# A change to a kernel

A Trainium2 kernel in Tile for eight cores. Each change is traced through the code before it is run; then its result is given, and at the end why.

## The inputs

From the reference program:

~~~python
kernel_name = 'mk_hybrid_d1_jaxref_r4_8af4b9'
~~~

The reference program's inputs, by name, type and shape, before any split over the cores:

~~~text
L0_attn_a_x: bfloat16 [16, 512, 256]
L0_attn_a_w_qkv: bfloat16 [768, 256]
L0_attn_a_w_out: bfloat16 [256, 256]
L0_attn_a_b_out: bfloat16 [256]
L0_attn_b_Wk: bfloat16 [256, 256]
L0_attn_b_bk: bfloat16 [256]
L0_attn_b_gk: bfloat16 [256]
L0_attn_b_betak: bfloat16 [256]
L0_attn_b_Wq: bfloat16 [256, 256]
L0_attn_b_bq: bfloat16 [256]
L0_attn_b_gq: bfloat16 [256]
L0_attn_b_betaq: bfloat16 [256]
L0_attn_b_Wv: bfloat16 [256, 256]
L0_attn_b_bv: bfloat16 [256]
L0_attn_b_gv: bfloat16 [256]
L0_attn_b_betav: bfloat16 [256]
L0_ffn_router_w: bfloat16 [256, 8]
L0_ffn_w1: bfloat16 [256, 1024]
L0_ffn_b1: bfloat16 [1024]
L0_ffn_w2: bfloat16 [1024, 256]
L0_ffn_b2: bfloat16 [256]
~~~

## The kernel

This version passes the check below. Lines that stand in the diff are not repeated here, as marked.

~~~python
import concourse.bass as bass
# ... lines 2 to 7 stand in the diff
ALU = mybir.AluOpType
AX = mybir.AxisListType
P = 128
B = 2
# ... lines 12 to 307 stand in the diff
        every = const.tile([P, 8, B * T * D], BF, name="every")
        with tc.collective(replica_groups=[list(range(8))], shared_outs=[every[:]], sems=1) as cc:
            (recv,) = cc.sems
            cc.remote_dma_broadcast_einops(every[:], mine[:], remote_sem=recv, repeat="R p f -> S p R f")
            cc.wait_inc(recv, 16, acquire=[every[:]])
        ov = out[:, :, :].rearrange("(r b) (t p) c -> p r b t c", r=8, p=P)
        for r in range(8):
            for b in range(B):
                eng = nc.sync if (r + b) % 2 == 0 else nc.scalar
                eng.dma_start(out=ov[:, r, b], in_=every[:, r, b * T * D:(b + 1) * T * D].rearrange("p (t c) -> p t c", t=T))
~~~

## The check

Each version is built for the chip and then run in the instruction-level simulator with its race detector on. The run must end, and the outputs must be finite and agree with the reference within bounds. A version can fail by a data race, a semaphore race, a deadlock, NaN or inf, wrong values, a read of memory that it has not written, or a refusal by the build. The simulator fills memory that was never written with NaN and refuses most reads of bytes that still belong to an earlier tile. Tile gives a tile its slot at its first write; tiles of one tag take their slots in the order in which the code first writes them, while other ready work may be reordered; a deadlock over slots is found when the kernel is built. The race detector takes semaphore waits and drains, with what follows from them, as order. Queue order serves between TensorE's matmuls and transposes, except in the row-tile case below; on another engine it does not order a compute instruction's write after an earlier compute instruction's read, whatever the distance. It also counts as data races, when nothing orders them, two engines on one PSUM bank and 32-partition quadrant, reads included; two matmuls from different row tiles of one tiling mode into one bank and quadrant; and two Pool instructions in which different Q7 cores both read or both write the same 16 partitions, the cores being counted from each operand's start partition. A wait on an engine's compute instruction covers its earlier compute instructions. Most reads of SBUF or PSUM bytes last written under another tensor's name are refused, padding included.

## Change 1, to the kernel above

~~~diff
--- before.py
+++ after.py
@@ -2,6 +2,7 @@
 import concourse.tile as tile
 from concourse import mybir
 from concourse.masks import make_identity
+from contextlib import ExitStack
 BF = mybir.dt.bfloat16
 F32 = mybir.dt.float32
 ACT = mybir.ActivationFunctionType
@@ -12,296 +13,392 @@
 T = 4
 D = 256
 F = 1024
+EPS = 1e-5
 def input_shard_spec():
     return {"L0_attn_a_x": (("core_a", "core_b", "hbm"), None, None)}
 def kernel(tc, ins, outs):
     nc = tc.nc
     I = {k.removeprefix("L0_"): v for k, v in ins.items()}
     out = outs[0]
-    from contextlib import ExitStack
+    V, S, G, PE = nc.vector, nc.scalar, nc.gpsimd, nc.tensor
+    gates, members = {}, {}
+    SETS = {0: "natural_log_exp_and_others", 1: "gelu_apprx_tanh_and_others",
+            2: "natural_log_exp_and_others", 3: "gelu_apprx_tanh_and_others"}
+    order = mybir.DependencyInfo(mybir.DependencyClass.NoSync, mybir.DependencyReason.DATA)
+    def after(a, b):
+        tc.add_manual_dep(a.ins, b.ins.name, order, reason="activation table order")
+    def phased(phase, inst):
+        if phase not in gates:
+            raise AssertionError(phase)
+        after(inst, gates[phase])
+        members.setdefault(phase, []).append(inst)
+        return inst
+    def open_phase(phase):
+        g = S.preload_act_table_set(SETS[phase])
+        for m in members.get(phase - 1, []):
+            after(g, m)
+        if phase - 1 in gates:
+            after(g, gates[phase - 1])
+        gates[phase] = g
     with ExitStack() as es:
         const = es.enter_context(tc.tile_pool(name="const", bufs=1))
         work = es.enter_context(tc.tile_pool(name="work", bufs=2))
-        psum = es.enter_context(tc.tile_pool(name="psum", bufs=3, space=bass.MemoryType.PSUM))
+        psum = es.enter_context(tc.tile_pool(name="psum", bufs=6, space=bass.MemoryType.PSUM))
         psumt = es.enter_context(tc.tile_pool(name="psumt", bufs=2, space=bass.MemoryType.PSUM))
-        V, S, G, PE = nc.vector, nc.scalar, nc.gpsimd, nc.tensor
+        def bank(name):
+            return psum.tile([P, 512], F32, tag="mm", name=name)
+        def tbank(name):
+            return psumt.tile([P, 1024], BF, tag="tr", name=name)
+        open_phase(0)
         x_t = [const.tile([P, T, D], BF, name=f"x{b}") for b in range(B)]
-        for b in range(B):
-            nc.sync.dma_start(out=x_t[b][:], in_=I["attn_a_x"][b].rearrange("(t p) c -> p t c", p=P))
         wq_nat = const.tile([P, 6, D], BF, name="wq_nat")
+        wo_nat = const.tile([P, 2, D], BF, name="wo_nat")
+        w1 = const.tile([P, 2, F], BF, name="w1")
+        w2 = const.tile([P, 8, D], BF, name="w2")
+        rw = const.tile([P, 2, 8], BF, name="rw")
+        wr = const.tile([P, 2, 3, D], BF, name="wr")
+        nc.sync.dma_start(out=x_t[0][:], in_=I["attn_a_x"][0].rearrange("(t p) c -> p t c", p=P))
         nc.scalar.dma_start(out=wq_nat[:], in_=I["attn_a_w_qkv"][:, :].rearrange("(j p) c -> p j c", p=P))
-        wo_nat = const.tile([P, 2, D], BF, name="wo_nat")
+        nc.sync.dma_start(out=x_t[1][:], in_=I["attn_a_x"][1].rearrange("(t p) c -> p t c", p=P))
         nc.scalar.dma_start(out=wo_nat[:], in_=I["attn_a_w_out"][:, :].rearrange("(j p) c -> p j c", p=P))
-        w1 = const.tile([P, 2, F], BF, name="w1")
+        nc.sync.dma_start(out=rw[:], in_=I["ffn_router_w"][:, :].rearrange("(j p) e -> p j e", p=P))
         nc.sync.dma_start(out=w1[:], in_=I["ffn_w1"][:, :].rearrange("(j p) f -> p j f", p=P))
-        w2 = const.tile([P, 8, D], BF, name="w2")
         nc.sync.dma_start(out=w2[:], in_=I["ffn_w2"][:, :].rearrange("(j p) c -> p j c", p=P))
-        rw = const.tile([P, 2, 8], BF, name="rw")
-        nc.sync.dma_start(out=rw[:], in_=I["ffn_router_w"][:, :].rearrange("(j p) e -> p j e", p=P))
-        wkqv = const.tile([P, 2, 768], BF, name="wkqv")
         for i, n in enumerate(("Wk", "Wq", "Wv")):
-            nc.sync.dma_start(out=wkqv[:, :, i * D:(i + 1) * D],
-                              in_=I[f"attn_b_{n}"][:, :].rearrange("(j p) d -> p j d", p=P))
-        vec = const.tile([16, P], BF, name="vec")
-        nc.gpsimd.dma_start(out=vec[0:8, :], in_=I["ffn_b1"][:].rearrange("(r c) -> r c", c=P))
-        for i, n in enumerate(("gk", "gq", "betak", "betaq")):
-            nc.gpsimd.dma_start(out=vec[8 + 2 * i:10 + 2 * i, :], in_=I[f"attn_b_{n}"][:].rearrange("(r c) -> r c", c=P))
-        brow = const.tile([1, 1024], BF, name="brow")
-        for i, n in enumerate(("attn_b_bk", "attn_b_bq", "attn_b_bv", "ffn_b2")):
-            nc.gpsimd.dma_start(out=brow[:, i * D:(i + 1) * D], in_=I[n][:].rearrange("(o c) -> o c", o=1))
-        rows = const.tile([P, 3, D], BF, name="rows")
-        for i, n in enumerate(("attn_a_b_out", "attn_b_gv", "attn_b_betav")):
-            nc.gpsimd.dma_start(out=rows[:, i, :], in_=I[n][:].rearrange("(o c) -> o c", o=1).partition_broadcast(P)
-                                if False else I[n][:].partition_broadcast(P))
+            nc.sync.dma_start(out=wr[:, :, i, :], in_=I[f"attn_b_{n}"][:, :].rearrange("(j p) d -> p j d", p=P))
         ident = const.tile([P, P], BF, name="ident")
         make_identity(nc, ident[:])
-        mask = const.tile([P, 8, 17], F32, name="mask")
+        rows = const.tile([P, 4, D], BF, name="rows")
+        R_BO, R_GV, R_BV, R_B2 = range(4)
+        vec = const.tile([16, P], BF, name="vec")
+        b3 = const.tile([3, D], BF, name="b3")
+        G.dma_start(out=rows[:, R_BO, :], in_=I["attn_a_b_out"][:].partition_broadcast(P))
+        mask = const.tile([P, 8, 16], F32, name="mask")
         V.memset(mask[:], 1.0)
         G.affine_select(out=mask[:], in_=mask[:], compare_op=ALU.is_ge, fill=0.0, base=0,
-                        pattern=[[-16, 8], [0, 17]], channel_multiplier=1)
+                        pattern=[[-16, 8], [0, 16]], channel_multiplier=1)
         G.affine_select(out=mask[:], in_=mask[:], compare_op=ALU.is_ge, fill=0.0, base=15,
-                        pattern=[[16, 8], [0, 17]], channel_multiplier=-1)
+                        pattern=[[16, 8], [0, 16]], channel_multiplier=-1)
+        def late_vectors():
+            G.dma_start(out=vec[0:8, :], in_=I["ffn_b1"][:].rearrange("(r c) -> r c", c=P))
+            G.dma_start(out=rows[:, R_B2, :], in_=I["ffn_b2"][:].partition_broadcast(P))
+            for i, n in enumerate(("gk", "gq", "betak")):
+                G.dma_start(out=vec[8 + 2 * i:10 + 2 * i, :],
+                            in_=I[f"attn_b_{n}"][:].rearrange("(r c) -> r c", c=P))
+            for i, n in enumerate(("bv", "bk", "bq")):
+                G.dma_start(out=b3[i:i + 1, :], in_=I[f"attn_b_{n}"][:].rearrange("(o c) -> o c", o=1))
+            G.dma_start(out=rows[:, R_GV, :], in_=I["attn_b_gv"][:].partition_broadcast(P))
+            G.dma_start(out=rows[:, R_BV, :], in_=I["attn_b_betav"][:].partition_broadcast(P))
         ones_row = const.tile([1, P], BF, name="ones_row")
         V.memset(ones_row[:], 1.0)
-        mhalf = const.tile([P, 16], F32, name="mhalf")
+        mhalf = const.tile([P, T], F32, name="mhalf")
         V.memset(mhalf[:], -0.5)
-        pv = psumt.tile([P, 1024], BF, tag="tr", name="pv")
-        PE.transpose(pv[:, 0:16], vec[:], ident[0:16, 0:16])
-        cvec = const.tile([P, 16], F32, name="cvec")
-        V.tensor_copy(cvec[:], pv[:, 0:16])
+        eps_c = const.tile([P, 1], F32, name="eps_c")
+        V.memset(eps_c[:], EPS)
+        avg = const.tile([P, P], BF, name="avg")
+        V.memset(avg[:], 1.0 / D)
+        va = [const.tile([P, T, 2, 129], BF, name=f"va{b}") for b in range(B)]
+        vb = [const.tile([P, T, 258], BF, name=f"vb{b}") for b in range(B)]
+        for b in range(B):
+            V.memset(va[b][:, :, :, 128:129], 1.0)
+            V.memset(vb[b][:, :, 256:258], 1.0)
         wqT = const.tile([P, 2, 768], BF, name="wqT")
         woT = const.tile([P, 2, D], BF, name="woT")
-        for j in range(2):
-            pt = psumt.tile([P, 1024], BF, tag="tr", name="pt")
-            for i in range(6):
-                PE.transpose(pt[:, i * P:(i + 1) * P], wq_nat[:, i, j * P:(j + 1) * P], ident[:])
-            S.copy(wqT[:, j, :], pt[:, 0:768])
-        pt = psumt.tile([P, 1024], BF, tag="tr", name="pt")
-        for j in range(2):
-            for i in range(2):
-                PE.transpose(pt[:, j * D + i * P:j * D + (i + 1) * P], wo_nat[:, i, j * P:(j + 1) * P], ident[:])
-        S.copy(woT[:].rearrange("p a b -> p (a b)"), pt[:, 0:512])
-        def rstd_of(mv, n, tag):
-            r = work.tile([P, n], F32, tag=f"rs{tag}", name=f"rs{tag}")
-            V.tensor_scalar(r[:], mv[:, :, 1], 1e-5, None, op0=ALU.add)
-            r2 = work.tile([P, n], F32, tag=f"rr{tag}", name=f"rr{tag}")
-            G.tensor_tensor(r2[:], r[:], mhalf[:, 0:n], op=ALU.pow)
-            return r2
-        def layernorm(x, tag):
-            mv = work.tile([P, T, 2], F32, tag="mv", name="mv")
-            for t in range(T):
-                st = work.tile([P, 6], F32, tag="st", name="st", bufs=6)
+        def prep_qkv():
+            for j in range(2):
+                pt = tbank("ptw")
+                for i in range(6):
+                    PE.transpose(pt[:, i * P:(i + 1) * P], wq_nat[:, i, j * P:(j + 1) * P], ident[:])
+                S.copy(wqT[:, j, :], pt[:, 0:768])
+        def prep_out():
+            pt = tbank("pto")
+            for j in range(2):
+                for i in range(2):
+                    PE.transpose(pt[:, j * D + i * P:j * D + (i + 1) * P], wo_nat[:, i, j * P:(j + 1) * P], ident[:])
+            S.copy(woT[:].rearrange("p a b -> p (a b)"), pt[:, 0:512])
+        cvec = const.tile([P, 20], F32, name="cvec")
+        gkq = const.tile([P, 2], F32, name="gkq")
+        bkq = const.tile([P, 2], F32, name="bkq")
+        wc = const.tile([P, 2, 3, D], BF, name="wc")
+        b3c = const.tile([3, D], BF, name="b3c")
+        def prep_b1():
+            pv = tbank("pv")
+            PE.transpose(pv[:, 0:16], vec[:], ident[0:16, 0:16])
+            V.tensor_copy(cvec[:, 0:14], pv[:, 0:14])
+        def prep_attn_b():
+            s = work.tile([P, 6], F32, tag="wsum", name="wsum")
+            wv6 = wr[:].rearrange("p j i d -> p (j i) d")
+            V.tensor_reduce(s[:], wv6, axis=AX.X, op=ALU.add)
+            m = work.tile([P, 6], F32, tag="wmean", name="wmean")
+            V.tensor_scalar(m[:], s[:], 1.0 / D, None, op0=ALU.mult)
+            wc6 = wc[:].rearrange("p j i d -> p (j i) d")
+            for k in range(6):
+                V.tensor_scalar(wc6[:, k, :], wv6[:, k, :], m[:, k:k + 1], None, op0=ALU.subtract)
+            sb = work.tile([3, 1], F32, tag="bsum", name="bsum")
+            V.tensor_reduce(sb[:], b3[:], axis=AX.X, op=ALU.add)
+            mb = work.tile([3, 1], F32, tag="bmean", name="bmean")
+            V.tensor_scalar(mb[:], sb[:], 1.0 / D, None, op0=ALU.mult)
+            V.tensor_scalar(b3c[:], b3[:], mb[:, 0:1], None, op0=ALU.subtract)
+            pv = tbank("pv3")
+            for j in range(2):
+                PE.transpose(pv[:, 4 * j:4 * j + 3], b3c[:, j * P:(j + 1) * P], ident[0:3, 0:3])
+            V.tensor_copy(cvec[:, 14:20].rearrange("p (j i) -> p j i", j=2),
+                          pv[:, 0:8].rearrange("p (j i) -> p j i", j=2)[:, :, 0:3])
+            V.tensor_tensor(gkq[:], cvec[:, 8:10], cvec[:, 10:12], op=ALU.mult)
+            V.tensor_tensor(bkq[:], cvec[:, 12:14], cvec[:, 10:12], op=ALU.mult)
+        def rstd_act(dst, src, n, phase, scale=1.0):
+            l = work.tile([P, n], F32, tag=f"ln{n}", name="lnv", bufs=3)
+            phased(phase, S.activation(l[:], src, ACT.Ln, bias=eps_c[:, 0:1], scale=scale))
+            phased(phase, S.activation(dst, l[:], ACT.Exp, scale=-0.5))
+        def layernorm(x, tag, phase=None):
+            mv = work.tile([P, T, 2], F32, tag="mv", name="mv", bufs=4)
+            for t in range(T):
+                st = work.tile([P, 6], F32, tag="st", name="st", bufs=8)
                 V.bn_stats(st[:], x[:, t, :])
                 V.bn_aggr(mv[:, t, :], st[:])
-            r = rstd_of(mv, T, "ln")
+            r = work.tile([P, T], F32, tag="rs", name="rs", bufs=4)
+            if phase is None:
+                ve = work.tile([P, T], F32, tag="ve", name="ve", bufs=4)
+                V.tensor_scalar(ve[:], mv[:, :, 1], EPS, None, op0=ALU.add)
+                G.tensor_tensor(r[:], ve[:], mhalf[:], op=ALU.pow)
+            else:
+                rstd_act(r[:], mv[:, :, 1], T, phase)
             xn = work.tile([P, T, D], BF, tag=f"xn{tag}", name="xn")
             for t in range(T):
                 V.tensor_scalar(xn[:, t, :], x[:, t, :], mv[:, t, 0:1], r[:, t:t + 1],
                                 op0=ALU.subtract, op1=ALU.mult)
             return xn
-        def transpose_tok(xn):
-            pt = psumt.tile([P, 2, T * P], BF, tag="tr", name="pt")
+        def transpose_tok(xn, eng):
+            pt = tbank("pt")
             for t in range(T):
                 for j in range(2):
-                    PE.transpose(pt[:, j, t * P:(t + 1) * P], xn[:, t, j * P:(j + 1) * P], ident[:])
-            xT = work.tile([P, 2, T * P], BF, tag="xT", name="xT", bufs=3)
-            V.tensor_copy(xT[:], pt[:])
+                    PE.transpose(pt[:, j * 512 + t * P:j * 512 + (t + 1) * P], xn[:, t, j * P:(j + 1) * P], ident[:])
+            xT = work.tile([P, 2, T * P], BF, tag="xT", name="xT", bufs=4)
+            flat = xT[:].rearrange("p j t -> p (j t)")
+            if eng is S:
+                S.copy(flat, pt[:])
+            else:
+                V.tensor_copy(flat, pt[:])
             return xT
-        vaug = [const.tile([P, T, 16, 17], BF, name=f"vaug{b}") for b in range(B)]
-        for b in range(B):
-            G.memset(vaug[b][:], 1.0)
-        vb = [const.tile([P, T, 258], BF, name=f"vb{b}") for b in range(B)]
-        for b in range(B):
-            G.memset(vb[b][:], 1.0)
         st_x = [x_t[b] for b in range(B)]
         def attn_a(b):
             x = st_x[b]
-            xn = layernorm(x, "a")
-            xT = transpose_tok(xn)
+            xn = layernorm(x, "a", 0)
+            xT = transpose_tok(xn, S)
             xb = work.tile([P, T, D], BF, tag="xb", name="xb")
-            G.tensor_tensor(xb[:], x[:], rows[:, 0:1, :].to_broadcast([P, T, D]), op=ALU.add)
-            pq = psum.tile([P, 2, 512], F32, tag="mm", name="pq")
+            G.tensor_tensor(xb[:], x[:], rows[:, R_BO:R_BO + 1, :].to_broadcast([P, T, D]), op=ALU.add)
+            k = work.tile([P, T, D], BF, tag="k", name="k")
+            for h in range(2):
+                pk, pv = bank("pk"), bank("pv")
+                for ps, lo in ((pk, 256), (pv, 512)):
+                    for u in range(2):
+                        t = 2 * h + u
+                        for j in range(2):
+                            PE.matmul(ps[:, u * D:(u + 1) * D], lhsT=xT[:, j, t * P:(t + 1) * P],
+                                      rhs=wqT[:, j, lo:lo + D], start=(j == 0), stop=(j == 1))
+                e = work.tile([P, 512], BF, tag="e", name="e", bufs=4)
+                phased(0, S.activation(e[:], pk[:], ACT.Exp))
+                e1 = work.tile([P, 512], BF, tag="e1", name="e1", bufs=4)
+                V.tensor_scalar(e1[:], e[:], 1.0, None, op0=ALU.min)
+                V.scalar_tensor_tensor(k[:, 2 * h:2 * h + 2, :].rearrange("p u c -> p (u c)"), in0=pk[:], scalar=1.0,
+                                       in1=e1[:], op0=ALU.add, op1=ALU.max)
+                S.copy(va[b][:, 2 * h:2 * h + 2, :, 0:128], pv[:].rearrange("p (u g c) -> p u g c", u=2, g=2))
+            qT = work.tile([P, 2, 512], BF, tag="qT", name="qT")
             for m in range(2):
+                pq = bank("pq")
                 for j in range(2):
-                    PE.matmul(pq[:, m, :], lhsT=wqT[:, j, m * P:(m + 1) * P], rhs=xT[:, j, :],
+                    PE.matmul(pq[:], lhsT=wqT[:, j, m * P:(m + 1) * P], rhs=xT[:, j, :],
                               start=(j == 0), stop=(j == 1))
-            e = work.tile([P, 2, 512], BF, tag="eq", name="eq")
-            S.activation(e[:], pq[:], ACT.Exp)
-            e1 = work.tile([P, 2, 512], BF, tag="e1", name="e1")
-            V.tensor_scalar(e1[:], e[:], 1.0, None, op0=ALU.min)
-            qT = work.tile([P, 2, 512], BF, tag="qT", name="qT")
-            V.scalar_tensor_tensor(qT[:], in0=pq[:], scalar=1.0, in1=e1[:], op0=ALU.add, op1=ALU.max)
-            k = work.tile([P, T, D], BF, tag="k", name="k")
-            for h in range(2):
-                pk = psum.tile([P, 2, 512], F32, tag="mm", name="pk")
-                for u in range(2):
-                    t = 2 * h + u
-                    for j in range(2):
-                        PE.matmul(pk[:, u, :], lhsT=xT[:, j, t * P:(t + 1) * P], rhs=wqT[:, j, 256:768],
-                                  start=(j == 0), stop=(j == 1))
-                ek = work.tile([P, 2, D], BF, tag="ek", name="ek")
-                S.activation(ek[:], pk[:, :, 0:D], ACT.Exp)
-                ek1 = work.tile([P, 2, D], BF, tag="ek1", name="ek1")
-                V.tensor_scalar(ek1[:], ek[:], 1.0, None, op0=ALU.min)
-                V.scalar_tensor_tensor(k[:, 2 * h:2 * h + 2, :], in0=pk[:, :, 0:D], scalar=1.0, in1=ek1[:],
-                                       op0=ALU.add, op1=ALU.max)
-                for u in range(2):
-                    S.copy(vaug[b][:, 2 * h + u, :, 0:16],
-                           pk[:, u, D:512].rearrange("p (h m) -> p h m", m=16))
-            pkv = psum.tile([P, 2, 512], F32, tag="mm", name="pkv")
+                e = work.tile([P, 512], BF, tag="e", name="e", bufs=4)
+                phased(0, S.activation(e[:], pq[:], ACT.Exp))
+                e1 = work.tile([P, 512], BF, tag="e1", name="e1", bufs=4)
+                V.tensor_scalar(e1[:], e[:], 1.0, None, op0=ALU.min)
+                V.scalar_tensor_tensor(qT[:, m, :], in0=pq[:], scalar=1.0, in1=e1[:], op0=ALU.add, op1=ALU.max)
+            pkv = bank("pkv")
             for g in range(2):
                 for t in range(T):
-                    PE.matmul(pkv[:, g, 0:136], lhsT=k[:, t, g * P:(g + 1) * P],
-                              rhs=vaug[b][:, t, 8 * g:8 * g + 8, :].rearrange("p h m -> p (h m)"),
+                    PE.matmul(pkv[:, g * 129:(g + 1) * 129], lhsT=k[:, t, g * P:(g + 1) * P], rhs=va[b][:, t, g, :],
                               start=(t == 0), stop=(t == T - 1))
-            kvbd = work.tile([P, 2, 136], BF, tag="kvbd", name="kvbd")
-            for g in range(2):
-                V.tensor_tensor(kvbd[:, g, :], pkv[:, g, 0:136], mask[:].rearrange("p h m -> p (h m)"), op=ALU.mult)
+            pkvv = pkv[:, 0:258].rearrange("p (g c) -> p g c", g=2)
+            kvbd = work.tile([P, 2, 128], BF, tag="kvbd", name="kvbd")
+            V.tensor_tensor(kvbd[:], pkvv[:, :, 0:128],
+                            mask[:].rearrange("p h m -> p (h m)").unsqueeze(1).to_broadcast([P, 2, 128]), op=ALU.mult)
+            ksbd = work.tile([P, 2, 8], BF, tag="ksbd", name="ksbd")
+            V.tensor_tensor(ksbd[:], pkvv[:, :, 128:129].to_broadcast([P, 2, 8]),
+                            mask[:, :, 0].unsqueeze(1).to_broadcast([P, 2, 8]), op=ALU.mult)
+            pd = bank("pd")
+            for t in range(T):
+                for g in range(2):
+                    PE.matmul(pd[:, t * 16 + g * 8:t * 16 + g * 8 + 8], lhsT=qT[:, g, t * P:(t + 1) * P],
+                              rhs=ksbd[:, g, :], start=True, stop=True)
+            den = work.tile([P, 64], F32, tag="den", name="den")
+            V.tensor_scalar(den[:], pd[:, 0:64], 1e-6, None, op0=ALU.add)
+            z = work.tile([P, 64], F32, tag="z", name="z")
+            V.reciprocal(z[:], den[:])
             at = work.tile([P, T, D], BF, tag="at", name="at")
             for h in range(2):
-                pn = psum.tile([P, 2, 512], F32, tag="mm", name="pn")
+                pn = bank("pn")
                 for u in range(2):
                     t = 2 * h + u
                     for g in range(2):
-                        PE.matmul(pn[:, u, g * 136:(g + 1) * 136], lhsT=qT[:, g, t * P:(t + 1) * P],
+                        PE.matmul(pn[:, u * D + g * P:u * D + (g + 1) * P], lhsT=qT[:, g, t * P:(t + 1) * P],
                                   rhs=kvbd[:, g, :], start=True, stop=True)
-                pnv = pn[:, :, 0:272].rearrange("p u (h m) -> p u h m", m=17)
-                den = work.tile([P, 2, 16], F32, tag="den", name="den")
-                V.tensor_scalar(den[:], pnv[:, :, :, 16], 1e-6, None, op0=ALU.add)
-                z = work.tile([P, 2, 16], F32, tag="z", name="z")
-                V.reciprocal(z[:], den[:])
-                V.tensor_tensor(at[:, 2 * h:2 * h + 2, :].rearrange("p u (h m) -> p u h m", m=16),
-                                pnv[:, :, :, 0:16], z[:].unsqueeze(3).to_broadcast([P, 2, 16, 16]), op=ALU.mult)
-            aT = transpose_tok(at)
+                V.tensor_tensor(at[:, 2 * h:2 * h + 2, :].rearrange("p u (h m) -> p (u h) m", m=16),
+                                pn[:].rearrange("p (a m) -> p a m", m=16),
+                                z[:, 32 * h:32 * h + 32].unsqueeze(2).to_broadcast([P, 32, 16]), op=ALU.mult)
+            aT = transpose_tok(at, S)
             x1 = work.tile([P, T, D], BF, tag="x1", name="x1")
-            po = psum.tile([P, T, D], F32, tag="mm", name="po")
+            for h in range(2):
+                po = bank("po")
+                for u in range(2):
+                    t = 2 * h + u
+                    for j in range(2):
+                        PE.matmul(po[:, u * D:(u + 1) * D], lhsT=aT[:, j, t * P:(t + 1) * P], rhs=woT[:, j, :],
+                                  start=(j == 0), stop=(j == 1))
+                V.tensor_tensor(x1[:, 2 * h:2 * h + 2, :].rearrange("p u c -> p (u c)"), po[:],
+                                xb[:, 2 * h:2 * h + 2, :].rearrange("p u c -> p (u c)"), op=ALU.add)
+            st_x[b] = x1
+        def ffn(b, tag, phase):
+            x = st_x[b]
+            xn = layernorm(x, "f", phase - 1 if b == 0 else None)
+            if phase not in gates:
+                open_phase(phase)
+            xT = transpose_tok(xn, V)
+            pr = bank("pr")
             for t in range(T):
                 for j in range(2):
-                    PE.matmul(po[:, t, :], lhsT=aT[:, j, t * P:(t + 1) * P], rhs=woT[:, j, :],
-                              start=(j == 0), stop=(j == 1))
-            V.tensor_tensor(x1[:], po[:], xb[:], op=ALU.add)
-            st_x[b] = x1
-        def ffn(b, tag):
-            x = st_x[b]
-            xn = layernorm(x, "f")
-            xT = transpose_tok(xn)
-            pr = psum.tile([P, T, 8], F32, tag="mm", name="pr")
-            for t in range(T):
-                for j in range(2):
-                    PE.matmul(pr[:, t, :], lhsT=xT[:, j, t * P:(t + 1) * P], rhs=rw[:, j, :],
+                    PE.matmul(pr[:, t * 8:(t + 1) * 8], lhsT=xT[:, j, t * P:(t + 1) * P], rhs=rw[:, j, :],
                               start=(j == 0), stop=(j == 1))
             top = work.tile([P, T, 8], F32, tag="top", name="top")
             for t in range(T):
-                V.max(top[:, t, :], pr[:, t, :])
+                V.max(top[:, t, :], pr[:, t * 8:(t + 1) * 8])
             dl = work.tile([P, 2, T], F32, tag="dl", name="dl")
-            V.tensor_tensor(dl[:, 0, :], top[:, :, 0], top[:, :, 1], op=ALU.subtract)
-            V.tensor_tensor(dl[:, 1, :], top[:, :, 1], top[:, :, 0], op=ALU.subtract)
+            G.tensor_tensor(dl[:, 0, :], top[:, :, 0], top[:, :, 1], op=ALU.subtract)
+            G.tensor_tensor(dl[:, 1, :], top[:, :, 1], top[:, :, 0], op=ALU.subtract)
             th = work.tile([P, 2, T], F32, tag="th", name="th")
-            S.activation(th[:], dl[:], ACT.Tanh, scale=0.5)
+            phased(phase, S.activation(th[:], dl[:], ACT.Tanh, scale=0.5))
             pw = work.tile([P, 2, T], F32, tag="pw", name="pw")
-            V.tensor_scalar(pw[:], th[:], 0.5, 0.5, op0=ALU.mult, op1=ALU.add)
+            G.tensor_scalar(pw[:], th[:], 0.5, 0.5, op0=ALU.mult, op1=ALU.add)
             sc = work.tile([P, T], F32, tag="sc", name="sc")
-            V.tensor_tensor(sc[:], pw[:, 0, :], pw[:, 1, :], op=ALU.add)
+            G.tensor_tensor(sc[:], pw[:, 0, :], pw[:, 1, :], op=ALU.add)
+            sb2 = work.tile([P, T, D], BF, tag="sb2", name="sb2")
+            G.tensor_tensor(sb2[:], rows[:, R_B2:R_B2 + 1, :].to_broadcast([P, T, D]),
+                            sc[:].unsqueeze(2).to_broadcast([P, T, D]), op=ALU.mult)
+            xs = work.tile([P, T, D], BF, tag="xs", name="xs")
+            G.tensor_tensor(xs[:], sb2[:], x[:], op=ALU.add)
             hT = work.tile([P, 8, 512], BF, tag="hT", name="hT")
-            for f2 in range(4):
-                ph = psum.tile([P, 2, 512], F32, tag="mm", name="ph")
-                for u in range(2):
-                    f = 2 * f2 + u
-                    for j in range(2):
-                        PE.matmul(ph[:, u, :], lhsT=w1[:, j, f * P:(f + 1) * P], rhs=xT[:, j, :],
-                                  start=(j == 0), stop=(j == 1))
-                    S.activation(hT[:, f, :], ph[:, u, :], ACT.Gelu_apprx_tanh, bias=cvec[:, f:f + 1])
+            for f in range(8):
+                ph = bank("ph")
+                for j in range(2):
+                    PE.matmul(ph[:], lhsT=w1[:, j, f * P:(f + 1) * P], rhs=xT[:, j, :],
+                              start=(j == 0), stop=(j == 1))
+                phased(phase, S.activation(hT[:, f, :], ph[:], ACT.Gelu_apprx_tanh, bias=cvec[:, f:f + 1]))
             x2 = work.tile([P, T, D], BF, tag="x2" + tag, name="x2")
             for h in range(2):
-                py = psum.tile([P, 2, 512], F32, tag="mm", name="py")
+                py = bank("py")
                 for u in range(2):
                     t = 2 * h + u
                     for f in range(8):
-                        PE.matmul(py[:, u, 0:D], lhsT=hT[:, f, t * P:(t + 1) * P], rhs=w2[:, f, :],
-                                  start=(f == 0), stop=False)
-                    PE.matmul(py[:, u, 0:D], lhsT=ones_row[:], rhs=brow[:, 768:1024], start=False, stop=True)
-                    V.scalar_tensor_tensor(x2[:, t, :], in0=py[:, u, 0:D], scalar=sc[:, t:t + 1], in1=x[:, t, :],
-                                           op0=ALU.mult, op1=ALU.add)
+                        PE.matmul(py[:, u * D:(u + 1) * D], lhsT=hT[:, f, t * P:(t + 1) * P], rhs=w2[:, f, :],
+                                  start=(f == 0), stop=(f == 7))
+                    V.scalar_tensor_tensor(x2[:, t, :], in0=py[:, u * D:(u + 1) * D], scalar=sc[:, t:t + 1],
+                                           in1=xs[:, t, :], op0=ALU.mult, op1=ALU.add)
             st_x[b] = x2
         def attn_b(b):
             x = st_x[b]
-            xn = layernorm(x, "b")
-            xT = transpose_tok(xn)
+            xn = layernorm(x, "b", None if b == 0 else 2)
+            xT = transpose_tok(xn, S)
+            p1 = work.tile([P, T, D], BF, tag="p1", name="p1")
+            G.tensor_tensor(p1[:], x[:], xn[:], op=ALU.add)
             pre = work.tile([P, T, D], BF, tag="pre", name="pre")
-            G.tensor_tensor(pre[:], x[:], xn[:], op=ALU.add)
-            y = work.tile([P, T, 768], BF, tag="y", name="y")
-            mv = work.tile([P, T, 3, 2], F32, tag="mvb", name="mvb")
-            for t in range(T):
-                py = psum.tile([P, 1024], F32, tag="mm", name="pyb")
-                for lo, hi in ((0, 512), (512, 768)):
-                    for j in range(2):
-                        PE.matmul(py[:, lo:hi], lhsT=xT[:, j, t * P:(t + 1) * P], rhs=wkqv[:, j, lo:hi],
-                                  start=(j == 0), stop=False)
-                    PE.matmul(py[:, lo:hi], lhsT=ones_row[:], rhs=brow[:, lo:hi], start=False, stop=True)
-                S.copy(y[:, t, :], py[:, 0:768])
-                for i in range(3):
-                    st = work.tile([P, 6], F32, tag="st", name="st", bufs=6)
-                    V.bn_stats(st[:], y[:, t, i * D:(i + 1) * D])
-                    V.bn_aggr(mv[:, t, i, :], st[:])
-            r = rstd_of(mv[:].rearrange("p t i s -> p (t i) s"), 12, "b")
-            yn = work.tile([P, T, 512], BF, tag="yn", name="yn")
-            v1 = work.tile([P, T, D], BF, tag="v1", name="v1")
-            for t in range(T):
-                for i in range(3):
-                    dst = yn[:, t, i * D:(i + 1) * D] if i < 2 else v1[:, t, :]
-                    V.tensor_scalar(dst, y[:, t, i * D:(i + 1) * D], mv[:, t, i, 0:1],
-                                    r[:, 3 * t + i:3 * t + i + 1], op0=ALU.subtract, op1=ALU.mult)
-            v2 = work.tile([P, T, D], BF, tag="v2", name="v2")
-            G.tensor_tensor(v2[:], v1[:], rows[:, 1:2, :].to_broadcast([P, T, D]), op=ALU.mult)
-            G.tensor_tensor(vb[b][:, :, 0:D], v2[:], rows[:, 2:3, :].to_broadcast([P, T, D]), op=ALU.add)
+            G.tensor_tensor(pre[:], p1[:], rows[:, R_BV:R_BV + 1, :].to_broadcast([P, T, D]), op=ALU.add)
             kq = work.tile([P, 2, 2, 512], BF, tag="kq", name="kq")
             for i in range(2):
-                pt = psumt.tile([P, 2, T * P], BF, tag="tr", name="pt")
-                for t in range(T):
+                pp = []
+                sq = work.tile([P, 2, 512], BF, tag="sq", name="sq")
+                for m in range(2):
+                    ps = bank("pkq")
                     for j in range(2):
-                        PE.transpose(pt[:, j, t * P:(t + 1) * P], yn[:, t, i * D + j * P:i * D + (j + 1) * P], ident[:])
-                for j in range(2):
-                    V.tensor_scalar(kq[:, i, j, :], pt[:, j, :], cvec[:, 8 + 2 * i + j:9 + 2 * i + j],
-                                    cvec[:, 12 + 2 * i + j:13 + 2 * i + j], op0=ALU.mult, op1=ALU.add)
+                        PE.matmul(ps[:], lhsT=wc[:, j, i, m * P:(m + 1) * P], rhs=xT[:, j, :],
+                                  start=(j == 0), stop=(j == 1))
+                    S.activation(sq[:, m, :], ps[:], ACT.Square, bias=cvec[:, 15 + 3 * m + i:16 + 3 * m + i])
+                    pp.append(ps)
+                pss = bank("pss")
+                for m in range(2):
+                    PE.matmul(pss[:], lhsT=avg[:], rhs=sq[:, m, :], start=(m == 0), stop=(m == 1))
+                rb = work.tile([P, 512], F32, tag="rb", name="rb")
+                rstd_act(rb[:], pss[:], 512, 2)
+                for m in range(2):
+                    bias = cvec[:, 15 + 3 * m + i:16 + 3 * m + i]
+                    if i == 1:
+                        V.scalar_tensor_tensor(kq[:, 1, m, :], in0=pp[m][:], scalar=bias, in1=rb[:],
+                                               op0=ALU.add, op1=ALU.mult)
+                    else:
+                        k1 = work.tile([P, 512], F32, tag="k1", name="k1")
+                        V.scalar_tensor_tensor(k1[:], in0=pp[m][:], scalar=bias, in1=rb[:],
+                                               op0=ALU.add, op1=ALU.mult)
+                        V.tensor_scalar(kq[:, 0, m, :], k1[:], gkq[:, m:m + 1], bkq[:, m:m + 1],
+                                        op0=ALU.mult, op1=ALU.add)
+            for h in range(2):
+                pv = bank("pvb")
+                ss = work.tile([P, 2], F32, tag="ss", name="ss")
+                for u in range(2):
+                    t = 2 * h + u
+                    for j in range(2):
+                        PE.matmul(pv[:, u * D:(u + 1) * D], lhsT=xT[:, j, t * P:(t + 1) * P], rhs=wc[:, j, 2, :],
+                                  start=(j == 0), stop=False)
+                    PE.matmul(pv[:, u * D:(u + 1) * D], lhsT=ones_row[:], rhs=b3c[0:1, :], start=False, stop=True)
+                for u in range(2):
+                    junk = work.tile([P, D], BF, tag="junk", name="junk")
+                    S.activation(junk[:], pv[:, u * D:(u + 1) * D], ACT.Square, accum_out=ss[:, u:u + 1])
+                rv = work.tile([P, 2], F32, tag="rv", name="rv")
+                rstd_act(rv[:], ss[:], 2, 2, scale=1.0 / D)
+                for u in range(2):
+                    V.scalar_tensor_tensor(vb[b][:, 2 * h + u, 0:D], in0=pv[:, u * D:(u + 1) * D], scalar=rv[:, u:u + 1],
+                                           in1=rows[:, R_GV, :], op0=ALU.mult, op1=ALU.mult)
             x3 = work.tile([P, T, D], BF, tag="x3", name="x3")
             nm = work.tile([P, T], F32, tag="nm", name="nm")
-            for h in range(2):
-                ps = psum.tile([P, 2, 512], F32, tag="mm", name="ps")
+            ri = work.tile([P, T], F32, tag="ri", name="ri")
+            for h in range(2):
                 pr = work.tile([P, 2, 512], BF, tag="pr", name="prb")
                 for u in range(2):
                     t = 2 * h + u
+                    ps = bank("psc")
                     for j in range(2):
-                        PE.matmul(ps[:, u, :], lhsT=kq[:, 0, j, t * P:(t + 1) * P], rhs=kq[:, 1, j, :],
+                        PE.matmul(ps[:], lhsT=kq[:, 0, j, t * P:(t + 1) * P], rhs=kq[:, 1, j, :],
                                   start=(j == 0), stop=(j == 1))
-                V.tensor_reduce(nm[:, 2 * h:2 * h + 2], ps[:], axis=AX.X, op=ALU.max, negate=True)
-                for u in range(2):
-                    S.activation(pr[:, u, :], ps[:, u, :], ACT.Exp, bias=nm[:, 2 * h + u:2 * h + u + 1])
-                pt = psumt.tile([P, 2, T, P], BF, tag="tr", name="ptp")
+                    V.tensor_reduce(nm[:, t:t + 1], ps[:], axis=AX.X, op=ALU.max, negate=True)
+                    phased(2, S.activation(pr[:, u, :], ps[:], ACT.Exp, bias=nm[:, t:t + 1]))
+                pt = tbank("ptp")
                 for u in range(2):
                     for L in range(T):
-                        PE.transpose(pt[:, u, L, :], pr[:, u, L * P:(L + 1) * P], ident[:])
+                        PE.transpose(pt[:, u * 512 + L * P:u * 512 + (L + 1) * P], pr[:, u, L * P:(L + 1) * P], ident[:])
                 pT = work.tile([P, 2, T, P], BF, tag="pT", name="pT")
-                V.tensor_copy(pT[:], pt[:])
-                pav = psum.tile([P, 2, 512], F32, tag="mm", name="pav")
-                for u in range(2):
+                V.tensor_copy(pT[:].rearrange("p u l t -> p (u l t)"), pt[:])
+                for u in range(2):
+                    t = 2 * h + u
+                    pav = bank("pav")
                     for L in range(T):
-                        PE.matmul(pav[:, u, 0:257], lhsT=pT[:, u, L, :], rhs=vb[b][:, L, 0:257],
+                        PE.matmul(pav[:, 0:257], lhsT=pT[:, u, L, :], rhs=vb[b][:, L, 0:257],
                                   start=(L == 0), stop=(L == T - 1))
-                ri = work.tile([P, 2], F32, tag="ri", name="ri")
-                V.reciprocal(ri[:], pav[:, :, 256])
-                for u in range(2):
-                    t = 2 * h + u
-                    V.scalar_tensor_tensor(x3[:, t, :], in0=pav[:, u, 0:D], scalar=ri[:, u:u + 1], in1=pre[:, t, :],
+                    V.reciprocal(ri[:, t:t + 1], pav[:, 256:257])
+                    V.scalar_tensor_tensor(x3[:, t, :], in0=pav[:, 0:D], scalar=ri[:, t:t + 1], in1=pre[:, t, :],
                                            op0=ALU.mult, op1=ALU.add)
             st_x[b] = x3
-        for b in range(B):
-            attn_a(b)
-        for b in range(B):
-            ffn(b, "m")
-        for b in range(B):
-            attn_b(b)
-        for b in range(B):
-            ffn(b, "o")
+        prep_qkv()
+        prep_out()
+        attn_a(0)
+        late_vectors()
+        attn_a(1)
+        prep_b1()
+        ffn(0, "m", 1)
+        prep_attn_b()
+        ffn(1, "m", 1)
+        open_phase(2)
+        attn_b(0)
+        attn_b(1)
+        ffn(0, "o", 3)
+        ffn(1, "o", 3)
         mine = const.tile([P, B * T * D], BF, name="mine")
         for b in range(B):
             G.tensor_copy(mine[:, b * T * D:(b + 1) * T * D], st_x[b][:].rearrange("p t c -> p (t c)"))
~~~

### Trace

1. Hunks in order.
 - Imports: `ExitStack` moves up and `EPS` is added.
 - Phases: gates from `S.preload_act_table_set`, with NoSync edges from `after`.
 - PSUM: `psum` goes to bufs=6 with one-bank tiles (tag `mm`); `psumt` stays at 2 (tag `tr`).
 - Loads: `wkqv` becomes `wr`; `brow` goes; `rows` has 4 rows; `b3` [3, D] is new; `vec` is still [16, P], but its loader `late_vectors` names three vectors where there were four. `mask` is 16 wide.
 - New constants: `eps_c`, `avg`, `va`, `wc`, `b3c`, `gkq`, `bkq`; `cvec` is [P, 20].
 - attn_a: denominators go to a bank `pd`, with `ksbd`.
 - ffn: `sb2` and `xs` on Pool, eight one-bank `ph`.
 - attn_b: mean-free weights, `sq`, `pss`, `rb`, and `betav` folded into `pre`.
 - Call order: the prep functions are interleaved with the layers.

2. PSUM space. `bank` is 512 × 4 = 2048 B and `tbank` is 1024 × 2 = 2048 B, so 6 + 2 = 8 banks, all that exist. It fits exactly.

3. SBUF space, padded to 32 B per partition.
 - Const: x 4096, wq_nat 3072, wo_nat 1024, w1 4096, w2 4096, rw 32, wr 3072, ident 256, rows 2048, vec 256, b3 512, mask 512, ones_row 256, mhalf and eps_c 64, avg 256, va 4160, vb 4160, wqT 3072, woT 1024, cvec, gkq and bkq 160, wc 3072, b3c 512, every 32768, mine 4096. Sum 76672.
 - Work, large tags: xna, xnf, xnb 12288; xT 8192; xb, k, e, e1, qT 20480; kvbd 1024; at, x1, sb2, xs 16384; hT 16384; x2m, x2o, p1, pre 16384; kq 8192; sq, rb, k1 12288; junk 1024; x3, pr, pT 12288; ln512 6144. Sum 131072. Small tags add about 2944, giving 134016.
 - Total 210688 against about 208 KiB. About 2,100 B remain, so the printed tiles fit.

4. Slot order. Can the gates close a cycle with six `mm` slots? In attn_a, `pk` and `pv` live together, then `pq`, `pkv`, `pd` and `pn` follow; in attn_b two `pkq` and one `pss` live together. At most three are needed at once in code order. Every `after` edge runs to an instruction the code has already traced: `open_phase(1)` in `ffn(0, ...)` follows both attn_a calls and the phase-0 layernorm, and `open_phase(3)` follows both attn_b calls. Tiles that live across layers (`x1`, `x2m`, `x3`, `x2o`) number two per tag, which equals bufs=2. With all edges pointing backward, no cycle appears.

5. Phases and tables. The `phased` calls use 0 (Ln, Exp), 1 (Tanh, Gelu), 2 (Ln, Exp) and 3. `ffn(1, "m", 1)` takes the Pool `pow` path because `phase - 1 if b == 0 else None` gives None. `attn_b(0)` does too. In `attn_b` the `Square` and `rstd_act` calls come after `open_phase(2)`. Square is not phased; the Trainium skill's page on ScalarE activation LUTs says cheap functions appear in every set and that the back end puts a load before activations needing one, so this gives no wrong value.

6. attn_a indices. `va[b]` columns 0:128 are written by `S.copy`, column 128 by `V.memset(va[b][:, :, :, 128:129], 1.0)`; `pkv` writes 0:129 and 129:258. The read `pkvv` is 0:258, all written. `pd` writes t*16 + g*8 + 0..7: 0..7 first, 56..63 last, and `pd[:, 0:64]` is read. The head order g*8+h per t matches `z[:, 32*h:32*h+32]`, since two tokens of 16 heads make 32. Accumulation groups in one bank run to the end one at a time.

7. attn_b indices. `b3` rows are bv, bk, bq. `prep_attn_b` puts them at cvec 14 + 3j + i, so bk lies at 15 + 3j and bq at 16 + 3j; the bias `15 + 3 * m + i` with i=0 for k and 1 for q agrees. `b3c[0:1, :]` is bv at partition 0, as is `ones_row`. The copy of `pv[:, 0:8]` takes only `[:, :, 0:3]`, so columns 3 and 7 are not read. Dropping betaq: the term k·betaq is constant along the softmaxed columns, so it cancels. Folding betav into `pre` holds because the rows of the softmax sum to one. The algebra is right.

8. Does anything read all of `vec`? The tile is `vec = const.tile([16, P], BF, name="vec")`. Its writers are `vec[0:8, :]` and `vec[8 + 2 * i:10 + 2 * i, :]` over `("gk", "gq", "betak")`:
 - i=0 gives rows 8:10.
 - i=1 gives rows 10:12.
 - i=2 gives rows 12:14.

 Rows 14 and 15 formerly held betaq; that fourth trip is gone, and no memset of `vec` is printed. The reader in `prep_b1` is `PE.transpose(pv[:, 0:16], vec[:], ident[0:16, 0:16])`, which takes all sixteen partitions.

9. Does the narrower copy save it? `V.tensor_copy(cvec[:, 0:14], pv[:, 0:14])` keeps the two bad columns out of `cvec`, provided the transpose moves values without mixing them. It does not alter the PE operand: partitions 14 and 15, 256 bytes each, are read as never-written NaN. The TensorE page gives a transpose as `out = in.T @ identity`; taken as arithmetic, NaN times zero would even spread to all columns. In either reading the instruction touches unwritten memory, and this happens on every schedule.

10. Remaining places. Pool operands `top`, `dl`, `pw`, `sc`, `xs`, `rows` lie in SBUF, so Pool never touches PSUM. Each Vector instruction with a PSUM input has only one: `in0=pk[:]` with `e1`, `in0=pp[m][:]` with `rb`, `po[:]` with `xb`. PSUM is written by TensorE alone. `hT` biases 0..7 come from `ffn_b1`. `ones_row` and `avg` are memset; `vb` columns 256:258 are memset and 0:256 written before `pav`. `rows` rows R_B2, R_GV and R_BV are loaded by `late_vectors`, traced before ffn and attn_b. These close.

11. Weighing. Space, slots, phases and algebra hold. The one fault is the transpose over `vec` rows 14:16, certain on every schedule and met in `prep_b1`. It is best named as a read of never-written memory, with NaN as the symptom; the only escape is a simulator that passes NaN through a transpose unremarked, the columns then being dropped. The forecast is failure by an unwritten read.

Verdict before the run: it reads memory that it has not written, or goes out of bounds (chance of passing: 20 in 100).

### Result

The version passed the check.

## Why change 1 passed

A near version read memory that it had not written, or went out of bounds:

~~~text
concourse.bass_interp.WorkerFailure: Worker process crashed during simulation: 1 (exit code 1), 2 (exit code 1), 3 (exit code 1), 4 (exit code 1), 5 (exit code 1), 6 (exit code 1), 7 (exit code 1), 8 (exit code 1)
Worker 1 raised RuntimeError: Attempt to read data for sbuf tensor woT_155 (id: 28) accessed memory that's uninitialized
(The other workers' errors are in this exception's `raised`, and on stderr.)
~~~

From that version to this one:

~~~diff
--- before.py
+++ after.py
@@ -387,7 +387,7 @@
             st_x[b] = x3
         prep_qkv()
+        prep_out()
         attn_a(0)
         late_vectors()
-        prep_out()
         attn_a(1)
         prep_b1()
~~~

The rule, from the code and the Tile language: dependencies follow the order in which the code traces accesses, so a tile's writer must be traced before its reader. `woT` is written only in `prep_out`, by `S.copy(woT[:].rearrange("p a b -> p (a b)"), pt[:, 0:512])`. It is read in `attn_a` by the `po` matmul, `rhs=woT[:, j, :]`. This version calls `prep_out()` before `attn_a(0)`, so the matmul waits for the copy.

The near version calls it after `attn_a(0)` and `late_vectors()`. The first `po` matmul then has no earlier writer to wait for, and the message names `woT_155` as uninitialized. The message does not name the reader; that matmul is the only reader of `woT` in the printed code.

The other weak place is `vec`: rows 14 and 15 have no printed writer, yet `PE.transpose(pv[:, 0:16], vec[:], ident[0:16, 0:16])` spans them. Row r becomes column r of `pv`, and `V.tensor_copy(cvec[:, 0:14], pv[:, 0:14])` leaves columns 14 and 15 behind. The pass shows that this read was not refused and that no NaN reached the outputs. Why the checker accepts those rows while refusing `woT` is shown by no printed line. The `vec` read on a chip: not run.

The trace in hindsight. Steps 8 and 9 found a real unwritten read, and it does happen "on every schedule", as step 9 says. The false step is in step 11, which went from that read to its refusal: "The forecast is failure by an unwritten read". Step 9 itself quoted the line that keeps columns 14 and 15 out of `cvec`, then set it aside. Its suggestion that NaN times zero could spread to all columns is contradicted by this run: columns 0 to 13 of `pv` feed `cvec`, and the outputs passed. Step 11 named an outcome that fits the pass, a transpose passing NaN through unremarked, only as an escape, though no printed line ruled it out.

Step 3 counted the bytes of `woT`, but no step set its write against its read. Step 10 checked that `late_vectors` was traced before `ffn` and `attn_b`, but not that `prep_out()` precedes `attn_a(0)`, the order the near version breaks. The printed call list shows it before any run.

The byte totals of step 3, listed tag by tag, and the indices of steps 6 and 7 recount correctly.

To carry over. When weight preparation is moved into functions that are called between layers, check for each prepared tile that its writing call is traced before the first layer that reads it. When a full-tile TensorE transpose (`PE.transpose`) covers unwritten rows, follow which output columns are read before forecasting a failure.
